# A change to a kernel

A Trainium2 kernel in raw Bass. Each change is traced through the code before it is run; then its result is given, and at the end why.

## The inputs

From the reference program:

~~~python
kernel_name = 'mk_adj_ffn_d2_adj_r2_697c00'
~~~

The reference program's inputs, by name, type and shape:

~~~text
x: float32 [2048, 256]
adj: float32 [2048, 2048]
L0_ffn_gate_w: float32 [64, 256]
L0_ffn_w1: float32 [64, 256, 128]
L0_ffn_w3: float32 [64, 256, 128]
L0_ffn_w2: float32 [64, 128, 256]
L0_ffn_sw1: float32 [256, 256]
L0_ffn_sw3: float32 [256, 256]
L0_ffn_sw2: float32 [256, 256]
L1_gnn_W_sa: float32 [256, 256]
L1_gnn_a_sa: float32 [1, 512]
L1_gnn_W_gcnb: float32 [256, 256]
L1_gnn_b_gcnb: float32 [256]
L1_gnn_Wa: float32 [1, 512]
L1_gnn_ba: float32 [1]
L1_gnn_Wb: float32 [1, 512]
L1_gnn_bb: float32 [1]
L1_ffn_Wg: float32 [256, 8]
L1_ffn_W1: float32 [8, 256, 256]
L1_ffn_b1: float32 [8, 256]
L1_ffn_W2: float32 [8, 256, 256]
L1_ffn_b2: float32 [8, 256]
L1_ffn_gamma: float32 [8, 256]
L1_ffn_beta: float32 [8, 256]
~~~

## The kernel

This version passes the check below. Parts that the changes do not touch are left out, as marked.

~~~python
from contextlib import ExitStack
import concourse.bass as bass
from concourse import mybir
P = 128
N = 2048
D = 256
NT = N // P
DC = D // P
E0, H0, CAP = 64, 128, 512
E1, H1 = 8, 256
TOPK = 2
ROUTE_SCALE = 2.5
EPS = 1e-5
PAIRS = N * TOPK
U = 4
V = 8
T0 = -(-(PAIRS // P + E0 - 1) // U) * U
T1 = PAIRS // P + E1 - 1
# ... lines 19 to 46 left out
def sweep(eng, step, first, lo, hi, last, per, chain=None, links=0):
    for t in range(first, lo):
        step(t, t, 0)
    turns = (hi - lo) // per
    with eng.Fori(0, turns) as i:
        if chain:
            chain.enter(i + 1, links)
        for c in range(lo, lo + per):
            step(per * i + c, c, i)
        if chain:
            chain.leave(turns + 1)
    for t in range(hi, last):
        step(t, t, 0)
def within(t, n):
    return not isinstance(t, int) or 0 <= t < n
def wait(eng, sem, value):
    if not isinstance(value, int) or value > 0:
        eng.wait_ge(sem, value)
def if_more(eng, tiles, rest, sems):
# ... lines 66 to 68 left out
    with eng.Else():
        for signal, value in sems:
            eng.sem_inc(signal, value)
def build(nc, x, adjb, gate, sw13, sw2, moe0, wgnn, wsaT, acol, wab, bab, bgcn, wg1, w1, w2, b1, b2, gamma, beta, out):
    ctx = ExitStack()
    with ctx:
# ... lines 75 to 80 left out
        xn_dram = [dram("xn0_dram", (N, D)), dram("xn1_dram", (N, D))]
        TT = [T0, T1]
# ... lines 83 to 95 left out
        xg = sb("xg", [P, U, D])
# ... lines 97 to 144 left out
        nrm = sb("nrm", [P, 2, P])
        rden = sb("rden", [P, 2])
        srn = sb("srn", [P, NT])
        vab = sb("vab", [P, NT, 2])
        att = sb("att", [P, U, 4])
        spare = rowsQ[:, :, :].rearrange("p t d -> p (t d)")
        lg, sel, rt1 = (spare[:, k * NT * E0:(k + 1) * NT * E0].rearrange("p (t e) -> p t e", e=E0) for k in range(3))
        mx8 = sb("mx8", [P, NT, 8])
        ix8 = sb("ix8", [P, NT, 8], U32)
        ixf = sb("ixf", [P, NT, TOPK])
        onehot = slbc[:, :].rearrange("p (k t e) -> p k t e", k=TOPK, e=E0)
        spare_b = spare[:, 3 * NT * E0:NT * DA].bitcast(BF16)
        cnt = spare_b[:, 0:NT * E0].rearrange("p (t e) -> p t e", e=E0)
        pre = spare_b[:, NT * E0:(2 * NT + 1) * E0].rearrange("p (t e) -> p t e", e=E0)
        tot = sb("tot", [P, 4, E0])
        tot_n = sb("tot_n", [P, E0])
        toti = sb("toti", [P, E0], I32)
        slot = sb("slot", [P, TOPK, NT])
        slot_i = sb("slot_i", [P, TOPK, NT], I32)
        sp_i = sb("sp_i", [P, TOPK, NT], I32)
        sp_f = sb("sp_f", [P, TOPK, NT])
        sq_f = sb("sq_f", [P, TOPK, NT])
        back = sb("back", [P, TOPK, NT], I32)
        wts = sb("wts", [P, TOPK, NT])
        ws = sb("ws", [P, 4, NT])
        et_f = sb("et_f", [P, 1])
        et_i = sb("et_i", [P, 1], I32)
        et_junk = sb("et_junk", [P, E0])
        et_row = [sb("et_row0", [1, T0], I32), sb("et_row1", [1, T1], I32)]
        tiles_i = sb("tiles_i", [1, 1], I32)
        tab = [sb("tab0", [P, T0], I32), sb("tab1", [P, T1], I32)]
        idx_t = sb("idx_t", [P, V, 1], I32)
        tab_f = sb("tab_f", [P, T0])
        tab_n = sb("tab_n", [P, T1])
        pair_tab = sb("pair_tab", [P, T1], I32)
        pair_t = sb("pair_t", [P, V, 1], I32)
        onehot_p = [b[:, :, :].rearrange("p a n -> p (a n)").bitcast(F16)[:, 0:TOPK * N].rearrange("p (k t q) -> p k t q", k=TOPK, q=P)
                    for b in (inc_buf, adj_buf)]
        rows_flat = rowsP[:, :, :].rearrange("p t d -> p (t d)")
        onehot_q = [rows_flat.bitcast(F16)[:, 0:TOPK * NT * T].rearrange("p (k t q) -> p k t q", k=TOPK, q=T) for T in TT]
        backs = [b[:, u, :] for b in (xg, y_sb) for u in range(U)]
        xg1, y1_sb = (adj_buf[:, h, :].rearrange("p (v d) -> p v d", v=V) for h in range(2))
        back4 = [adj_buf[:, 0, :], adj_buf[:, 1, :], w1_rows[:, 0:N], w1_rows[:, N:2 * N]]
# ... lines 188 to 194 stand in the diff
            out_done gb_in w12_in pool_passed waits_passed wcol_ready sc_ready proj_used""".split()
        s = {n: sem(n) for n in names}
        x_in = [sem(f"x_in{i}") for i in range(4)]
        adj4_in = [sem(f"adj4_in{i}") for i in range(4)]
        adj_in = [sem(f"adj_in{i}") for i in range(2)]
        xn_out = [sem(f"xn_out{i}") for i in range(2)]
        m = [{n: sem(f"{n}_{l}") for n in "idx_ready tr_done x_ready h_done th_ready g_ready y_done y_ready wt_ready var_ready sd_ready pair_ready".split()}
             for l in range(2)]
        xg_in = [sem(f"xg_in{i}") for i in range(U)]
        xg_more = [sem(f"xg_more{i}") for i in range(U)]
        wm_in = [sem(f"wm_in{i}") for i in range(U)]
        wm_more = [sem(f"wm_more{i}") for i in range(U)]
        y_more = [sem(f"y_more{i}") for i in range(U)]
        y_out = [sem(f"y_out{i}") for i in range(U)]
        back_in = [sem(f"back_in{i}") for i in range(2 * U)]
        back_used = sem("back_used")
        y1_out = [sem(f"y1_out{i}") for i in range(V)]
        xg1_in = [sem(f"xg1_in{i}") for i in range(V)]
        back4_in = [sem(f"back4_in{i}") for i in range(4)]
        block = ctx.enter_context(nc.Block())
        tiled = [a.rearrange("(t p) d -> t p d", p=P) for a in xn_dram]
        y_tiled = [a.rearrange("(t p) d -> t p d", p=P) for a in y_dram]
        CONSTS = 12
        @block.sync
        def _(sp):
            def load_adj(t, dst, signal):
                sp.dma_start(dst, adjb[bass.ds(t, 1), :, :].rearrange("a p n -> (a p) n")).then_inc(signal, 16)
            load_adj(0, adj4[0], adj4_in[0])
            for q in range(4):
                sp.dma_start(xs[:, 4 * q:4 * q + 4, :], x[4 * q * P:(4 * q + 4) * P, :].rearrange("(t p) d -> p t d", p=P)).then_inc(x_in[q], 16)
            for u in range(1, 4):
                load_adj(u, adj4[u], adj4_in[u])
            for dst, src in ((gate_sb[:, :, :], gate), (sw13_sb[:, :, :], sw13), (sw2_sb[:, :, :], sw2),
                             (wc_sb[:, :, 0:D], wgnn[:, :, 0:D]), (wc_sb[:, :, DA:DA + D], wgnn[:, :, D:2 * D]),
                             (wsaT_sb[:, :, :], wsaT), (acol_sb[:, :, :], acol), (wab_sb[:, :, :], wab),
                             (bab_sb[:, :], bab.partition_broadcast(P)), (bgcn_sb[:, :], bgcn.partition_broadcast(P)),
                             (wg1_sb[:, :, :], wg1), (b1_sb[:, :, :], b1),):
                sp.dma_start(dst, src).then_inc(s["const_in"], 16)
            sp.wait_ge(s["fill_ready"], 1)
            with sp.Fori(MAIN // U, T0 // U) as i:
                sp.dma_start(y_dram[0].rearrange("(i u p) d -> i p u d", u=U, p=P)[bass.ds(i, 1), :, :, :].rearrange("a p u d -> (a p) u d"),
                             xg[:, :, :]).then_inc(s["filled"], 16)
            def store_row(layer, t, c):
                half = c % 2
                sp.wait_ge(s["ln_ready"], 2 * NT * layer + t + 1)
                sp.dma_start(tiled[layer][bass.ds(t, 1), :, :].rearrange("a p n -> (a p) n"), xn_t[:, half, :]).then_inc(xn_out[half], 16)
            def loads_and_rows(t, c, i):
                if within(t + 4, NT):
                    sp.wait_ge(s["inc_ready"], t + 1)
                    load_adj(t + 4, adj4[c % 4], adj4_in[c % 4])
                if within(t - 3, NT):
                    store_row(0, t - 3, c - 3)
            sweep(sp, loads_and_rows, 0, 4, NT - 4, NT + 3, 4)
# ... lines 248 to 252 left out
            def load_w(t, u, loads):
                e = sp.value_load(et_row[0][0:1, bass.ds(t, 1)], min_val=0, max_val=E0 - 1)
                sp.dma_start(wm[:, u, :], moe0[bass.ds(e, 1), :, :].rearrange("a p n -> (a p) n")).then_inc(loads[u], 16)
            def store_y(layer, t, u, stores):
                sp.wait_ge(m[layer]["y_ready"], t + 1)
                sp.dma_start(y_tiled[layer][bass.ds(t, 1), :, :].rearrange("a p n -> (a p) n"), y_sb[:, u, :]).then_inc(stores[u], 16)
# ... lines 259 to 274 left out
            sp.wait_ge(s["inc_ready"], NT)
            for half in range(2):
                load_adj(half, adj_buf[:, half, :], adj_in[half])
            def loads_and_rows1(t, c, i):
                if within(t + 2, NT):
# ... lines 280 to 282 left out
                if within(t - 2, NT):
                    store_row(1, t - 2, c - 2)
            sweep(sp, loads_and_rows1, 0, 2, NT - 2, NT, 2)
            sp.wait_ge(s["pe_done"], NT)
            sp.dma_start(gam_bc, gamma.rearrange("e d -> (e d)").partition_broadcast(P).rearrange("p (e d) -> p e d", e=E1)).then_inc(s["gb_in"], 16)
            sp.dma_start(bet_bc, beta.rearrange("e d -> (e d)").partition_broadcast(P).rearrange("p (e d) -> p e d", e=E1)).then_inc(s["gb_in"], 16)
            sp.dma_start(b2_sb, b2.rearrange("(a e) d -> a e d", a=1)).then_inc(s["gb_in"], 16)
            for t in range(NT - 2, NT):
                store_row(1, t, t)
            routed(1)
            for v in range(V):
                sp.wait_ge(y1_out[v], 16 * len(range(v, T1, V)))
            for q in range(4):
                for k in range(TOPK):
                    sp.dma_start(back4[q].rearrange("p (k t d) -> p k t d", k=TOPK, d=D)[:, k],
                                 y_dram[1].rearrange("(k q t p) d -> k q p t d", k=TOPK, q=4, p=P)[k, q]).then_inc(back4_in[q], 16)
            with sp.Fori(0, NT) as i:
                sp.wait_ge(s["x3_done"], NT + i + 1)
                sp.dma_start(out.rearrange("(t p) d -> t p d", p=P)[bass.ds(i, 1), :, :].rearrange("a p n -> (a p) n"),
                             xs[:, bass.ds(i, 1), :].rearrange("p a d -> p (a d)")).then_inc(s["out_done"], 16)
            sp.wait_ge(s["out_done"], 16 * NT)
        @block.gpsimd
        def _(pool):
            own = Chain(pool, s["pool_ch"])
            own.link(pool.memset(ident[:, :], 0.0))
            own.link(pool.memset(tri_b[:, :], 1.0))
            own.link(pool.affine_select(out=ident[:, :], in_=ident[:, :], compare_op=ALU.not_equal, fill=1.0, base=0,
                                        pattern=[[-1, P]], channel_multiplier=1))
            own.link(pool.affine_select(out=tri_b[:, :], in_=tri_b[:, :], compare_op=ALU.is_gt, fill=0.0, base=0,
                                        pattern=[[1, P]], channel_multiplier=-1))
            own.link(pool.memset(ones_b[:, :], 1.0))
            own.link(pool.memset(ones_e[:, :], 1.0))
            own.link(pool.memset(ones_f[:, :], 1.0))
            own.link(pool.iota(iota_e[:, :], pattern=[[1, P]], base=0, channel_multiplier=0, allow_small_or_imprecise_dtypes=True))
            own.link(pool.iota(tile_no[:, :], pattern=[[0, 1]], base=0, channel_multiplier=1, allow_small_or_imprecise_dtypes=True))
            own.link(pool.iota(token_no[:, :], pattern=[[P, NT]], base=1, channel_multiplier=1, allow_small_or_imprecise_dtypes=True))
            own.link(pool.memset(eps_sb[:, :], EPS))
            pool.sem_inc(s["consts"], 1)
            own.link(pool.tensor_copy(iota_h[:, :], iota_e[:, :]))
            pool.tensor_copy(token_h[:, :], token_no[:, :]).then_inc(s["halves"], 1)
            pool.memset(xg[:, :, :], 0.0).then_inc(s["fill_ready"], 1)
            def add_adj(t, u):
                half = u % 2
                pool.wait_ge(s["head_ready"], t + 1)
                pool.tensor_tensor(inc_buf[:, half, :], inc_buf[:, half, :], adj4[u], ALU.add).then_inc(s["inc_ready"], 1)
# ... lines 328 to 341 stand in the diff
                    pool.wait_ge(xn_out[half], 16 * (NT // 2) * (layer + 1))
                for u in range(V if layer else U):
                    gather_rows(layer, u, u, False, xg1_in if layer else xg_in)
                if layer == 0:
                    with pool.Fori(1, MAIN // U) as i:
                        for u in range(U):
# ... lines 348 to 354 stand in the diff
                                        in_=y1_sb[:, u, :], in_offset=None,
                                        bounds_check=PAIRS - 1, oob_is_err=False).then_inc(y1_out[u], 16)
            def gather_results():
                for u in range(U):
                    pool.wait_ge(y_out[u], 16 * (MAIN // U))
                n = 0
                for t in range(NT):
                    for k in range(TOPK):
                        if n >= 2 * U:
                            pool.wait_ge(back_used, n - 2 * U + 1)
                        pool.indirect_dma_start(out=backs[n % (2 * U)], out_offset=None, in_=y_dram[0],
                                                in_offset=bass.IndirectOffsetOnAxis(ap=back[:, k, t:t + 1], axis=0)).then_inc(back_in[n % (2 * U)], 16)
                        n += 1
            pool.wait_ge(s["filled"], 16 * (T0 - MAIN) // U)
            gather_tiles(0)
            def gather_more():
                with pool.Fori(MAIN // U, T0 // U) as i:
                    for u in range(U):
                        gather_rows(0, U * i + u, u, True, xg_more)
                for q in y_more:
                    pool.wait_ge(q, 16 * (T0 - MAIN) // U)
            pool.wait_ge(s["rt_ready"], 1)
            pool.wait_ge(m[0]["tr_done"], MAIN)
            if_more(pool, tiles_i[0:1, 0:1], gather_more, [(m[0]["idx_ready"], T0 - MAIN), (s["pool_passed"], T0 - MAIN)])
            gather_results()
            gather_tiles(1)
# ... lines 381 to 387 stand in the diff
        @block.scalar
        def _(act):
            act.wait_ge(s["consts"], 1)
            def sqrt_var(n):
                act.wait_ge(s["stats_ready"], n)
                act.activation(rstd[:, :], mv[:, :, 1], ACT.Sqrt, bias=eps_sb[:, 0:1]).then_inc(s["rstd_ready"], 1)
            def sqrt_count(t, half, reused):
                act.wait_ge(s["count_done"], t + 1)
                if reused:
                    wait(act, s["head_ready"], t - 1)
                act.activation(nrm[:, half, :], bank[half][:, 0:P], ACT.Sqrt).then_inc(s["nrm_ready"], 1)
            def sqrt_row(g, c):
                act.wait_ge(s["stats_ready"], g + 2)
                act.activation(rsl[:, c % 2:c % 2 + 1], mvl[:, c % 2, 1:2], ACT.Sqrt, bias=eps_sb[:, 0:1]).then_inc(s["rstd_ready"], 1)
            def copy_T(g, t, half, full):
                act.wait_ge(s["tr_done"], g + 2)
                wait(act, s["proj_done"], g)
                src = bank[4 + half][:, 0:D].rearrange("p (c n) -> p c n", c=DC)
                if full:
                    act.activation(xT[:, :, bass.ds(t * P, P)], src, ACT.Copy)
                act.activation(xT_t[:, half, :, :], src, ACT.Copy).then_inc(s["xts_ready"], 1)
            act.sem_inc(s["proj_done"], 1)
            def aggregation_step(t, c, i):
                if within(t + 1, NT):
                    sqrt_count(t + 1, (c + 1) % 2, c >= 1)
                if within(t - 2, NT):
                    sqrt_row(t - 2, c)
                if within(t - 4, NT):
                    copy_T(t - 4, t - 4, c % 2, True)
            sqrt_count(0, 0, False)
            sqrt_var(1)
            sweep(act, aggregation_step, 0, 6, NT - 2, NT + 4, 2)
            act.dma_start(w1_sb[:, :, :], w1.rearrange("e p n -> p e n")).then_inc(s["w12_in"], 16)
            act.dma_start(w2_sb[:, :, :], w2.rearrange("e p n -> p e n")).then_inc(s["w12_in"], 16)
            act.wait_ge(s["proj_done"], NT + 1)
            act.activation(lg[:, 0:NT // 2, :], bank[6][:, :].rearrange("p (t e) -> p t e", e=E0), ACT.Copy).then_inc(s["lg_ready"], 1)
            act.activation(lg[:, NT // 2:NT, :], bank[7][:, :].rearrange("p (t e) -> p t e", e=E0), ACT.Copy).then_inc(s["lg_ready"], 1)
            act.wait_ge(s["sc_ready"], 1)
            act.activation(ws[:, 0:2, :], mx8[:, :, 0:TOPK].rearrange("p t k -> p k t"), ACT.Exp, scale=-1.0).then_inc(s["w0_ready"], 1)
            def shared_tanh(c):
                for h in range(2):
                    act.wait_ge(s["sh_h"], 2 * c + h + 1)
                    if c:
                        act.wait_ge(s["sh_g"], 2 * (c - 1) + h + 1)
# ... lines 432 to 434 left out
            def copy_x(layer, t, half, reused):
                act.wait_ge(m[layer]["tr_done"], t + 1)
                if reused:
                    act.wait_ge(m[layer]["h_done"], t - 1)
                act.activation(xT_t[:, half, :, :], bank[half][:, 0:D].rearrange("p (c n) -> p c n", c=DC), ACT.Copy).then_inc(m[layer]["x_ready"], 1)
            def tanh_z(t, half, reused):
                act.wait_ge(m[0]["h_done"], t + 1)
                if reused:
                    wait(act, m[0]["g_ready"], t - 1)
# ... lines 444 to 493 left out
            def gates(t, half):
                act.wait_ge(s["pa_done"], t + 1)
                wait(act, s["o_ready"], t)
                for k in range(2):
                    act.activation(att[:, half, k:k + 1], bank[2 + half][:, D + k:D + k + 1], ACT.Tanh, scale=0.5,
                                   bias=vab[:, bass.ds(t, 1), k]).then_inc(s["at_t"], 1)
            def tanh_o(t, half):
                act.wait_ge(s["o_ready"], t + 1)
                wait(act, s["x3_done"], t)
# ... lines 503 to 505 left out
            def attention_step(t, c, i):
                if within(t + 2, NT):
                    exp_e(t + 2)
                if within(t - 3, NT):
                    copy_T(2 * NT + t - 3, t - 3, (c + 1) % 2, False)
                if within(t, NT):
                    gates(t, c % 2)
                    tanh_o(t, c % 2)
                if within(t - 1, NT):
                    sqrt_row(2 * NT + t - 1, c - 1)
            sweep(act, attention_step, 0, 4, NT - 2, NT + 3, 2)
# ... lines 517 to 520 left out
            def copy_w1(t, half, reused):
                e = act.value_load(et_row[1][0:1, bass.ds(t, 1)], min_val=0, max_val=E1 - 1)
                if reused:
                    act.wait_ge(m[1]["h_done"], t - 1)
                act.activation(w1_t[:, half, :], w1_sb[:, bass.ds(e, 1), :].rearrange("p a n -> p (a n)"), ACT.Copy).then_inc(m[1]["wt_ready"], 1)
            def relu_h(t, half, reused):
                e = act.value_load(et_row[1][0:1, bass.ds(t, 1)], min_val=0, max_val=E1 - 1)
                act.wait_ge(m[1]["h_done"], t + 1)
                if reused:
                    wait(act, m[1]["y_done"], t - 1)
                for c in range(DC):
                    act.activation(g_t[:, half, c, :], bank[2 + half][:, c * P:(c + 1) * P], ACT.Relu,
                                   bias=b1_sb[:, bass.ds(e, 1), c]).then_inc(m[1]["g_ready"], 1)
# ... lines 534 to 537 left out
            act.wait_ge(s["const_in"], 16 * CONSTS)
# ... lines 539 to 541 left out
            def expert_step1(t, c, i):
                if within(t + 1, T1):
                    copy_w1(t + 1, (c + 1) % 2, c >= 1)
                    copy_x(1, t + 1, (c + 1) % 2, c >= 1)
                if within(t, T1):
                    relu_h(t, c % 2, True)
                if within(t - 3, T1):
                    sd_y(t - 3, (c - 3) % U)
            sweep(act, expert_step1, 0, 4, T1 // V * V - 4, T1 + 3, V)
        @block.vector
        def _(dve):
            own = Chain(dve, s["dve"])
            link = own.link
            dve.sem_inc(s["tr_done"], 1)
            dve.wait_ge(s["consts"], 1)
            def normalise(dst, t):
                return dve.tensor_scalar(dst, xs[:, t, :], mv[:, t, 0:1], rstd[:, t:t + 1], ALU.subtract, ALU.mult)
            def mask_adj(t, turn, u):
                dve.wait_ge(adj4_in[u], 16 * turn + 16)
                wait(dve, s["count_done"], t - 1)
                dve.tensor_scalar(mask[:, u % 2, :], adj4[u], 0.0, None, ALU.is_gt).then_inc(s["mask_ready"], 1)
# ... lines 563 to 572 left out
            def heads(t, u, reused):
                half = u % 2
                dve.wait_ge(s["nrm_ready"], t + 1)
                if reused:
                    wait(dve, s["prod_done"], t - 1)
                link(dve.tensor_scalar(nrm[:, half, :], nrm[:, half, :], 1e-12, None, ALU.max))
                link(dve.reciprocal(nrm[:, half, :], nrm[:, half, :]))
                dve.scalar_tensor_tensor(out=inc_buf[:, half, :].rearrange("p (t i) -> p t i", i=P),
                                         in0=adj4[u].rearrange("p (t i) -> p t i", i=P), scalar=0.0,
                                         in1=nrm[:, half, :].unsqueeze(1).to_broadcast([P, NT, P]),
                                         op0=ALU.is_gt, op1=ALU.mult).then_inc(s["head_ready"], 1)
            def passed():
                dve.sem_inc(s["waits_passed"], 1)
            def statistics(t, half):
                passed()
                link(dve.bn_stats(st6l[:, half, :], xs[:, bass.ds(t, 1), :].rearrange("p a d -> p (a d)")))
                passed()
                dve.bn_aggr(mvl[:, half, :], st6l[:, half, :]).then_inc(s["stats_ready"], 1)
            def normalise_row(g, layer, t, c):
# ... lines 592 to 594 left out
                wait(dve, s["tr_done"], g)
                wait(dve, xn_out[half], 16 * (NT // 2) * layer + 8 * (t - half))
                dve.tensor_scalar(xn_t[:, half, :], xs[:, bass.ds(t, 1), :].rearrange("p a d -> p (a d)"), mvl[:, half, 0:1], rsl[:, half:half + 1],
                                  ALU.subtract, ALU.mult).then_inc(s["ln_ready"], 1)
            def finish_rows(t, half):
                dve.wait_ge(s["prod_done"], t + 1)
                link(dve.reciprocal(rden[:, half:half + 1], bank[2 + half][:, D:D + 1]))
                row = xs[:, bass.ds(t, 1), :].rearrange("p a d -> p (a d)")
                dve.scalar_tensor_tensor(out=row, in0=bank[2 + half][:, 0:D], scalar=rden[:, half:half + 1], in1=row,
                                         op0=ALU.mult, op1=ALU.add).then_inc(s["x1_done"], 1)
                dve.wait_ge(s["x1_done"], t + 1)
# ... lines 606 to 612 left out
            last.then_inc(s["ln0_done"], 1)
            heads(1, 1, False)
            mask_adj(2, 0, 2)
            def aggregation_step(t, c, i):
                if within(t, NT):
                    heads(t, c % 4, True)
                if within(t + 1, NT):
                    mask_adj(t + 1, i + (c + 1) // 4, (c + 1) % 4)
                if within(t - 2, NT):
                    finish_rows(t - 2, c % 2)
                if within(t - 3, NT):
                    normalise_row(t - 3, 0, t - 3, c - 3)
            sweep(dve, aggregation_step, 2, 6, NT - 2, NT + 3, 4, own, 20)
            def choose(layer):
                E, T = (E0, T0) if layer == 0 else (E1, T1)
# ... lines 628 to 635 left out
                dve.sem_inc(s["sc_ready"], 1)
# ... lines 637 to 640 left out
                for k in range(TOPK):
                    last = dve.tensor_tensor(oh[:, k], iota_e[:, 0:E].unsqueeze(1).to_broadcast([P, NT, E]),
# ... lines 643 to 648 left out
                dve.sem_inc(s["cnt_ready"], 1)
            def weigh(layer):
                E = E1 if layer else E0
                dve.wait_ge(s["pos_done"], layer + 1)
                dve.tensor_copy(tot_n[:, 0:E], bank[5][:, 256:256 + E]).then_inc(s["totals_read"], 1)
                dve.wait_ge(s["w0_ready"], layer + 1)
                if layer == 0:
# ... lines 656 to 660 left out
                    for k in range(TOPK):
                        last = dve.scalar_tensor_tensor(out=wts[:, k, :], in0=ws[:, k, :], scalar=ROUTE_SCALE, in1=ws[:, 3, :], op0=ALU.mult, op1=ALU.mult)
# ... lines 663 to 667 left out
            def count_tiles(layer):
                E = E1 if layer else E0
                dve.wait_ge(s["totals_read"], layer + 1)
# ... lines 671 to 686 left out
            def place(layer):
                E = E1 if layer else E0
                oh = onehot[:, :, :, 0:E]
                if layer == 0:
# ... lines 691 to 695 left out
                    for b in range(2):
                        pos = bank[6 + b][:, :].rearrange("p (t e) -> p t e", e=E)
                        h = slice(b * NT // 2, (b + 1) * NT // 2)
                        last = dve.tensor_tensor(rt1[:, h, :], rt1[:, h, :], pos, ALU.add)
# ... lines 700 to 713 left out
            def onehots(layer):
                T = TT[layer]
                dve.wait_ge(s["halves"], 1)
                for k in range(TOPK):
                    last = dve.tensor_tensor(onehot_q[layer][:, k], iota_h[:, 0:T].unsqueeze(1).to_broadcast([P, NT, T]),
# ... lines 719 to 722 left out
                    dve.tensor_tensor(onehot_p[layer][:, k], iota_h[:, :].unsqueeze(1).to_broadcast([P, NT, P]),
                                      sp_h[:, k, :].unsqueeze(2).to_broadcast([P, NT, P]), ALU.is_equal).then_inc(s["oh_ready"], 1)
                if layer == 0:
                    link(dve.tensor_scalar(sq_f[:, :, :], slot[:, :, :], DROPPED, None, ALU.is_lt))
                    link(dve.tensor_tensor(slot[:, :, :], slot[:, :, :], sq_f[:, :, :], ALU.mult))
                    link(dve.tensor_tensor(wts[:, :, :], wts[:, :, :], sq_f[:, :, :], ALU.mult))
                    link(dve.tensor_copy(back[:, :, :], slot[:, :, :]))
            def keep_table(layer):
                dve.wait_ge(s["table_done"], layer + 1)
                T = TT[layer]
                link(dve.tensor_copy(tab_f[:, 0:T], bank[6][:, 0:T]))
                link(dve.scalar_tensor_tensor(out=tab_f[:, 0:T], in0=tab_f[:, 0:T], scalar=-1.0, in1=bank[6][:, T0:T0 + T], op0=ALU.add, op1=ALU.add))
                link(dve.tensor_copy(tab[layer][:, :], tab_f[:, 0:T]))
                link(dve.tensor_scalar(tab[layer][:, :], tab[layer][:, :], N - 1, None, ALU.bitwise_and))
                if layer:
                    link(dve.tensor_scalar(tab_n[:, :], tab_f[:, 0:T], 0.0, NOWHERE, ALU.is_lt, ALU.mult))
                    link(dve.tensor_tensor(tab_n[:, :], tab_n[:, :], tab_f[:, 0:T], ALU.add))
                    link(dve.tensor_scalar(tab_f[:, 0:T], bank[6][:, T0:T0 + T], 0.0, float(N), ALU.is_gt, ALU.mult))
                    link(dve.tensor_tensor(tab_n[:, :], tab_n[:, :], tab_f[:, 0:T], ALU.add))
                    link(dve.tensor_copy(pair_tab[:, :], tab_n[:, :]))
                else:
                    link(dve.memset(rowsP[:, :, D:DA], 1.0))
                dve.sem_inc(s["tab_ready"], 1)
            choose(0)
            def shared_gates(c):
                for h in range(2):
                    dve.wait_ge(s["sh_t"], 2 * c + h + 1)
                    link(dve.scalar_tensor_tensor(out=sav[:, h, :], in0=sth[:, h, :], scalar=1.0, in1=bank[2 * h][:, :], op0=ALU.add, op1=ALU.mult))
                    if c:
                        dve.wait_ge(s["sh_y"], 4 * c)
                    dve.scalar_tensor_tensor(out=sg[:, h, :], in0=bank[2 * h + 1][:, :], scalar=0.5, in1=sav[:, h, :],
                                             op0=ALU.mult, op1=ALU.mult).then_inc(s["sh_g"], 1)
            def shared_add(t):
                dve.wait_ge(s["sh_y"], t + 1)
                dve.tensor_tensor(xs[:, t, :], bank[4 + t % 2][:, 0:D], xs[:, t, :], ALU.add).then_inc(s["sh_x"], 1)
            shared_gates(0)
            weigh(0)
            shared_add(0)
            shared_add(1)
            count_tiles(0)
            shared_add(2)
            shared_add(3)
            place(0)
            shared_gates(1)
# ... lines 767 to 776 stand in the diff
                if reused:
                    wait(dve, m[0]["y_done"], t - 1)
                dve.scalar_tensor_tensor(out=g_t[:, half, 0, :], in0=bank[2 + half][:, P:2 * P], scalar=0.5, in1=av[:, half, 0:P],
                                         op0=ALU.mult, op1=ALU.mult).then_inc(m[0]["g_ready"], 1)
            def copy_y(stores, t, u, turn):
                dve.wait_ge(m[0]["y_done"], t + 1)
                wait(dve, stores[u], 16 * turn)
                dve.tensor_copy(y_sb[:, u, :], bank[4 + u % 2][:, 0:D]).then_inc(m[0]["y_ready"], 1)
            def gated(first, n):
                stores = y_more if first else y_out
                gate_h(first, 0, first > 0)
                gate_h(first + 1, 1, first > 0)
                copy_y(stores, first, 0, 0)
                gate_h(first + 2, 0, True)
                copy_y(stores, first + 1, 1, 0)
                turns = (n - 4) // U
                def step(t, u, turn):
                    gate_h(t, u % 2, True)
                    copy_y(stores, t - 1, (u - 1) % U, turn)
                def some(i):
                    for j in range(U):
                        step(first + U * i + 3 + j, (3 + j) % U, i + (j >= 2))
                rolled(dve, turns, some, own, U)
                for t in range(first + U * turns + 3, first + n):
                    gate_h(t, t % 2, True)
                    copy_y(stores, t - 1, (t - 1) % U, (t - 1 - first) // U)
                copy_y(stores, first + n - 1, (n - 1) % U, (n - 1) // U)
            gated(0, MAIN)
            dve.wait_ge(s["rt_ready"], 1)
            for q in y_out:
                dve.wait_ge(q, 16 * MAIN // U)
            if_more(dve, tiles_i[0:1, 0:1], lambda: gated(MAIN, T0 - MAIN),
                    [(m[0]["g_ready"], T0 - MAIN), (m[0]["y_ready"], T0 - MAIN), (s["dve"], T0 - MAIN)])
            shared_gates(3)
            dve.wait_ge(s["const_in"], 16 * CONSTS)
            dve.wait_ge(s["wcol_ready"], DC)
            link(dve.tensor_copy(slw[:, :, :], wc_sb[:, :, D:D + 1].to_broadcast([P, DC, P])))
            link(dve.tensor_copy(wc_sb[:, :, DA + D:2 * DA], wab_sb[:, :, 0:2]))
            link(dve.tensor_copy(wv_sb[:, :, :], wab_sb[:, :, 2:4]))
            link(dve.tensor_scalar(half_bab[:, :], bab_sb[:, :], 0.5, None, ALU.mult))
            dve.sem_inc(s["gnn_in"], 1)
            def combine(t):
                for k in range(TOPK):
                    n = TOPK * t + k
# ... lines 821 to 824 left out
            def norm_t(t):
                dve.wait_ge(s["rstd_ready"], 1 + NT + t + 1)
                link(dve.reciprocal(rstd[:, t:t + 1], rstd[:, t:t + 1]))
                dve.wait_ge(s["tr_done"], NT + t)
# ... lines 829 to 844 left out
            def exponents(t):
                v = lambda a: a.rearrange("p (t i) -> p t i", i=P)
                link(dve.tensor_tensor(v(negs[:, :]), slbc[:, bass.ds(t * P, P)].unsqueeze(1).to_broadcast([P, NT, P]),
                                       srn[:, :].unsqueeze(2).to_broadcast([P, NT, P]), ALU.add))
                dve.scalar_tensor_tensor(out=negs[:, :], in0=negs[:, :], scalar=0.01, in1=negs[:, :], op0=ALU.mult, op1=ALU.min).then_inc(s["e_neg"], 1)
            def attention(t, turn, half, reused):
                dve.wait_ge(s["e_exp"], t + 1)
                dve.wait_ge(adj_in[half], 16 * turn + 16)
                if reused:
# ... lines 854 to 866 left out
                dve.scalar_tensor_tensor(out=av[:, half, :], in0=bank[half][:, 0:D], scalar=att[:, half, 2:3], in1=av[:, half, :],
                                         op0=ALU.mult, op1=ALU.add).then_inc(s["o_ready"], 1)
            def add_nodes(t, half):
                dve.wait_ge(s["o_t"], t + 1)
                row = xs[:, bass.ds(t, 1), :].rearrange("p a d -> p (a d)")
                link(dve.scalar_tensor_tensor(out=row, in0=th[:, half, :], scalar=0.5, in1=row, op0=ALU.mult, op1=ALU.add))
                dve.tensor_scalar(row, row, 0.5, None, ALU.add).then_inc(s["x3_done"], 1)
                dve.wait_ge(s["x3_done"], t + 1)
                statistics(t, half)
            dve.wait_ge(s["slbc_ready"], 4)
            exponents(0)
            attention(0, 0, 0, False)
            exponents(1)
            attention(1, 0, 1, False)
            exponents(2)
            finish_nodes(0, 0)
            def attention_step(t, c, i):
                if within(t + 1, NT):
                    attention(t + 1, i + (c + 1) // 2, (c + 1) % 2, True)
                if within(t + 2, NT):
                    exponents(t + 2)
                if within(t - 1, NT):
                    add_nodes(t - 1, (c - 1) % 2)
                if within(t - 2, NT):
                    normalise_row(2 * NT + t - 2, 1, t - 2, c)
                if within(t, NT):
                    finish_nodes(t, c % 2)
            sweep(dve, attention_step, 1, 3, NT - 3, NT + 2, 2, own, 20)
            choose(1)
            weigh(1)
            count_tiles(1)
            place(1)
            onehots(1)
            keep_table(1)
            dve.wait_ge(s["et_in"], 32)
            dve.wait_ge(s["gb_in"], 48)
            def expert_step1(t, c, i):
                u, w, v = c % U, (c - 2) % U, (c - 2) % V
                if within(t - 2, T1):
                    e = dve.value_load(et_row[1][0:1, bass.ds(t - 2, 1)], min_val=0, max_val=E1 - 1)
                    dve.wait_ge(m[1]["sd_ready"], t - 1)
                    link(dve.reciprocal(att[:, w, 1:2], att[:, w, 0:1]))
                    wait(dve, y1_out[v], 16 * (i + (c - 2) // V))
                    normed = dve.tensor_scalar(y1_sb[:, v, :], bank[4 + w][:, 0:D], mvl[:, w, 0:1], att[:, w, 1:2], ALU.subtract, ALU.mult)
# ... lines 911 to 916 stand in the diff
                    dve.bn_stats(st6l[:, c % 2, :], bank[4 + u][:, 0:D]).then_inc(s["st_y"], 1)
                if within(t - 2, T1):
                    dve.wait_ge(s["scaled"], t - 1)
                    dve.tensor_tensor(y1_sb[:, v, :], y1_sb[:, v, :], bet_bc[:, bass.ds(e, 1), :].rearrange("p a d -> p (a d)"), ALU.add).then_inc(m[1]["y_ready"], 1)
                if within(t, T1):
# ... lines 922 to 928 stand in the diff
                for k in range(TOPK):
                    for j in range(4):
                        t = 4 * q + j
                        last = dve.scalar_tensor_tensor(out=xs[:, t, :], in0=rows[:, k, j, :], scalar=wts[:, k, t:t + 1], in1=xs[:, t, :],
                                                        op0=ALU.mult, op1=ALU.add)
                        if k:
                            last.then_inc(s["x3_done"], 1)
                    if k == 0:
                        link(last)
        @block.tensor
        def _(pe):
            pe.wait_ge(s["consts"], 1)
            def count(t, half, reused):
                pe.wait_ge(s["mask_ready"], t + 1)
                if reused:
                    pe.wait_ge(s["nrm_ready"], t - 1)
                for j in range(NT):
                    last = pe.matmul(bank[half][:, 0:P], ones_b[:, :], mask[:, half, j * P:(j + 1) * P], start=(j == 0), stop=(j == NT - 1))
                last.then_inc(s["count_done"], 1)
            def product(ready, t, half, lhs, rhs, cols, dst, done):
                pe.wait_ge(ready, t + 1)
                for j in range(NT):
                    last = pe.matmul(dst[:, 0:cols], lhs[:, half, j * P:(j + 1) * P], rhs[:, j, 0:cols], start=(j == 0), stop=(j == NT - 1))
                last.then_inc(done, 1)
            def aggregate(t, half, reused):
                if reused:
                    wait(pe, s["x1_done"], t - 1)
                product(s["inc_ready"], t, half, inc_buf, rowsP, D + 1, bank[2 + half], s["prod_done"])
            count(0, 0, False)
            count(1, 1, False)
            pe.wait_ge(s["const_in"], 16 * CONSTS)
            pe.wait_ge(s["ln0_done"], 1)
            aggregate(0, 0, False)
            def transposes(g, half):
                pe.wait_ge(s["ln_ready"], g + 1)
                for c in range(DC):
                    last = pe.transpose(bank[4 + half][:, c * P:(c + 1) * P], xn_t[:, half, c * P:(c + 1) * P], ident[:, :])
                last.then_inc(s["tr_done"], 1)
            def logits(phase, t, half, w, dst):
                g = NT * phase + t
                pe.wait_ge(s["xts_ready"], g + 1)
                for c in range(DC):
                    last = pe.matmul(dst, xT_t[:, half, c, :], w[:, c, :], start=(c == 0), stop=(c == DC - 1))
                last.then_inc(s["proj_done"], 1)
            def aggregation_step(t, c, i):
                if within(t + 1, NT):
                    count(t + 1, (c + 1) % 2, c >= 1)
                if within(t, NT):
                    aggregate(t, c % 2, True)
                if within(t - 3, NT):
                    transposes(t - 3, (c - 3) % 2)
                if within(t - 4, NT):
                    logits(0, t - 4, c % 2, gate_sb, banks67[:, bass.ds((t - 4) * E0, E0)])
            sweep(pe, aggregation_step, 1, 5, NT - 1, NT + 4, 2)
# ... lines 983 to 1015 left out
            for c in range(3):
# ... lines 1017 to 1022 left out
                if c == 0:
                    pe.wait_ge(s["totals_read"], 1)
# ... lines 1025 to 1030 left out
            def tr_x(layer, loads, rows, t, half, turn, reused):
                pe.wait_ge(loads, 16 * turn + 16)
                if reused:
                    wait(pe, m[layer]["x_ready"], t - 1)
                for c in range(DC):
                    last = pe.transpose(bank[half][:, c * P:(c + 1) * P], rows[:, c * P:(c + 1) * P], ident[:, :])
                last.then_inc(m[layer]["tr_done"], 1)
            def hidden0(loads, t, u, turn, reused):
# ... lines 1039 to 1041 left out
                if reused:
                    wait(pe, m[0]["g_ready"], t - 1)
# ... lines 1044 to 1054 left out
            def tr_x0(loads, t, u, turn, reused):
                tr_x(0, loads[u], xg[:, u, :], t, u % 2, turn, reused)
            def experts0(first, n):
                later, b = first > 0, first // U
                loads, weights = (xg_more, wm_more) if later else (xg_in, wm_in)
# ... lines 1060 to 1082 left out
            if_more(pe, tiles_i[0:1, 0:1], lambda: experts0(MAIN, T0 - MAIN),
                    [(m[0][q], T0 - MAIN) for q in ("tr_done", "h_done", "y_done")])
# ... lines 1085 to 1122 left out
            def attend(t, turn, half, reused):
                if reused:
# ... lines 1125 to 1130 left out
            def attention_step(t, c, i):
                if within(t, NT):
                    attend(t, i + c // 2, c % 2, c >= 2)
                if within(t - 2, NT):
                    transposes(2 * NT + t - 2, c % 2)
                if within(t - 3, NT):
                    logits(2, t - 3, (c - 3) % 2, wg1_sb, bank[6][:, bass.ds((t - 3) * E1, E1)])
            sweep(pe, attention_step, 0, 4, NT, NT + 3, 2)
            positions(1, E1, [bank[7]], bank[5])
            fill_table(1)
            def hidden1(t, u, reused):
# ... lines 1142 to 1144 left out
                if reused:
                    wait(pe, m[1]["g_ready"], 2 * t - 2)
# ... lines 1147 to 1151 left out
            def down1(t, u):
                half = u % 2
                e = pe.value_load(et_row[1][0:1, bass.ds(t, 1)], min_val=0, max_val=E1 - 1)
                pe.wait_ge(m[1]["g_ready"], 2 * t + 2)
                if not isinstance(t, int) or t >= U:
                    wait(pe, m[1]["y_ready"], t - U + 1)
                for k in range(DC):
                    pe.matmul(bank[4 + u][:, 0:D], g_t[:, half, k, :], w2_sb[:, bass.ds(e, 1), k * D:(k + 1) * D].rearrange("p a d -> p (a d)"), start=(k == 0), stop=False)
                pe.matmul(bank[4 + u][:, 0:D], ones_f[0:1, :], b2_sb[0:1, bass.ds(e, 1), :].rearrange("p a d -> p (a d)"), start=False, stop=True).then_inc(m[1]["y_done"], 1)
# ... lines 1161 to 1163 left out
            def expert_step1(t, c, i):
                if within(t + 1, T1):
                    tr_x(1, xg1_in[(c + 1) % V], xg1[:, (c + 1) % V, :], t + 1, (c + 1) % 2, i + (c + 1) // V, c >= 1)
                if within(t, T1):
                    hidden1(t, c % U, c >= 2)
                if within(t - 1, T1):
                    down1(t - 1, (c - 1) % U)
            sweep(pe, expert_step1, -1, V - 1, T1 // V * V - 1, T1 + 1, V)
def kernel(x, adj, L0_ffn_gate_w, L0_ffn_w1, L0_ffn_w3, L0_ffn_w2, L0_ffn_sw1, L0_ffn_sw3, L0_ffn_sw2, L1_gnn_W_sa, L1_gnn_a_sa,
# ... lines 1173 to 1185 left out
    columns = np.concatenate([wa[:, :D], wb[:, :D], wa[:, D:], wb[:, D:]], axis=0).T
    arrays = {
# ... lines 1188 to 1190 left out
        "sw13": np.concatenate([chunked(L0_ffn_sw1), chunked(L0_ffn_sw3)], axis=2),
        "sw2": chunked(L0_ffn_sw2),
        "moe0": np.concatenate([per_expert(L0_ffn_w1), per_expert(L0_ffn_w3), per_expert(L0_ffn_w2)], axis=2),
        "wgnn": np.concatenate([chunked(L1_gnn_W_sa), chunked(L1_gnn_W_gcnb)], axis=2),
# ... lines 1195 to 1214 left out
~~~

## The check

Each version is built for the chip and then run in the instruction-level simulator with its race detector on. The run must end, and the outputs must be finite and agree with the reference within bounds. A version can fail by a data race, a semaphore race, a deadlock, NaN or inf, wrong values, a read of memory that it has not written, or a refusal by the build. The simulator fills memory that was never written with NaN and refuses most reads of bytes that still belong to an earlier tile.

## Change 1, to the kernel above

~~~diff
--- before.py
+++ after.py
@@ -188,7 +188,7 @@
         bank = [ctx.enter_context(nc.psum_tensor(f"bank{i}", [P, 512], F32)) for i in range(6)]
         banks67 = ctx.enter_context(nc.psum_tensor("banks67", [P, 1024], F32))
         bank += [banks67[:, 0:512], banks67[:, 512:1024]]
-        names = """totals_read halves ln0_done scaled st_y fill_ready filled const_in consts mask_ready count_done nrm_ready head_ready inc_ready adj_free prod_done x1_done
+        names = """idx1_ready totals_read halves ln0_done scaled st_y fill_ready filled const_in consts mask_ready count_done nrm_ready head_ready inc_ready adj_free prod_done x1_done
             dve pool_ch stats_ready rstd_ready ln_ready tr_done xts_ready xT_ready proj_done gnn_in
             lg_ready cnt_ready pos_done rt_ready  oh_ready table_done tab_ready et_in sh_h sh_t sh_g sh_y sh_x
             w0_ready slw_ready slbc_done slbc_ready e_neg e_exp e_ready pa_done pe_done at_z at_t o_ready o_t x3_done
@@ -328,14 +328,16 @@
             with pool.Fori(0, NT // 4) as i:
                 for u in range(4):
                     add_adj(4 * i + u, u)
-            def gather_rows(layer, t, u, wait, signals=xg_in):
-                if wait:
-                    pool.wait_ge(m[layer]["tr_done"], t - (V if layer else U) + 1)
+            def gather(layer, u, signals):
+                pool.indirect_dma_start(out=(xg1 if layer else xg)[:, u, :], out_offset=None, in_=xn_dram[layer],
+                                        in_offset=bass.IndirectOffsetOnAxis(ap=idx_t[:, u, 0:1], axis=0)).then_inc(signals[u], 16)
+            def gather_rows(layer, t, u, reused, signals=xg_in):
+                if reused:
+                    pool.wait_ge(m[layer]["tr_done"], t - U + 1)
                 pool.tensor_copy(idx_t[:, u, :], tab[layer][:, bass.ds(t, 1)]).then_inc(m[layer]["idx_ready"], 1)
                 pool.wait_ge(m[layer]["idx_ready"], t + 1)
                 pool.sem_inc(s["pool_passed"], 1)
-                pool.indirect_dma_start(out=(xg1 if layer else xg)[:, u, :], out_offset=None, in_=xn_dram[layer],
-                                        in_offset=bass.IndirectOffsetOnAxis(ap=idx_t[:, u, 0:1], axis=0)).then_inc(signals[u], 16)
+                gather(layer, u, signals)
             def gather_tiles(layer):
                 pool.wait_ge(s["tab_ready"], layer + 1)
                 for half in range(2):
@@ -348,7 +350,6 @@
                             gather_rows(layer, U * i + u, u, True)
             def scatter_results(t, u):
                 pool.wait_ge(m[1]["y_ready"], t + 1)
-                pool.tensor_copy(pair_t[:, u, :], pair_tab[:, bass.ds(t, 1)]).then_inc(m[1]["pair_ready"], 1)
                 pool.wait_ge(m[1]["pair_ready"], t + 1)
                 pool.sem_inc(s["pool_passed"], 1)
                 pool.indirect_dma_start(out=y_dram[1], out_offset=bass.IndirectOffsetOnAxis(ap=pair_t[:, u, 0:1], axis=0),
@@ -381,7 +382,9 @@
             LAG = 8
             def expert_step1(t, c, i):
                 if within(t, T1):
-                    gather_rows(1, t, c % V, True, xg1_in)
+                    pool.wait_ge(s["idx1_ready"], t - V + 1)
+                    pool.sem_inc(s["pool_passed"], 1)
+                    gather(1, c % V, xg1_in)
                 if within(t - LAG, T1):
                     scatter_results(t - LAG, (c - LAG) % V)
             sweep(pool, expert_step1, V, V, T1 // V * V, T1 + LAG, V)
@@ -767,10 +770,10 @@
             for t in range(4, 8):
                 shared_add(t)
             onehots(0)
+            keep_table(0)
             shared_gates(2)
             for t in range(8, 12):
                 shared_add(t)
-            keep_table(0)
             def gate_h(t, half, reused):
                 dve.wait_ge(m[0]["th_ready"], t + 1)
                 link(dve.scalar_tensor_tensor(out=av[:, half, 0:P], in0=th[:, half, 0:P], scalar=1.0, in1=bank[2 + half][:, 0:P], op0=ALU.add, op1=ALU.mult))
@@ -911,6 +914,7 @@
                     link(normed)
                     scaled = dve.tensor_tensor(y1_sb[:, v, :], y1_sb[:, v, :], gam_bc[:, bass.ds(e, 1), :].rearrange("p a d -> p (a d)"), ALU.mult)
                     scaled.then_inc(s["scaled"], 1)
+                    dve.tensor_copy(pair_t[:, v, :], pair_tab[:, bass.ds(t - 2, 1)]).then_inc(m[1]["pair_ready"], 1)
                 if within(t, T1):
                     dve.wait_ge(m[1]["y_done"], t + 1)
                     passed()
@@ -922,7 +926,9 @@
                     dve.wait_ge(s["st_y"], t + 1)
                     passed()
                     dve.bn_aggr(mvl[:, u, :], st6l[:, c % 2, :]).then_inc(m[1]["var_ready"], 1)
-            sweep(dve, expert_step1, 0, V + 2, T1 // V * V + 2, T1 + 2, V, own, 2 * V)
+                if within(t + V, T1) and within(t, T1):
+                    dve.tensor_copy(idx_t[:, c % V, :], tab[1][:, bass.ds(t + V, 1)]).then_inc(s["idx1_ready"], 1)
+            sweep(dve, expert_step1, 0, V + 2, V + 2 + (T1 - 2 * V - 2) // V * V, T1 + 2, V, own, 2 * V)
             for q in range(4):
                 dve.wait_ge(back4_in[q], 16 * TOPK)
                 rows = back4[q].rearrange("p (k t d) -> p k t d", k=TOPK, d=D)
~~~

### Trace

1. The hunks, in order.
 - Names: a new semaphore `idx1_ready`.
 - Pool gathers: `gather` is split out of `gather_rows`, whose reuse wait becomes `t - U + 1`.
 - `scatter_results`: loses its Pool copy into `pair_t` and keeps both waits.
 - Pool `expert_step1`: waits on `idx1_ready`, then calls `gather(1, c % V, xg1_in)`; it no longer copies into `idx_t` or waits on `tr_done`.
 - DVE: `keep_table(0)` moves ahead of `shared_gates(2)` and `shared_add(8..11)`.
 - DVE `expert_step1`: gains a copy into `pair_t[:, v, :]`.
 - DVE `expert_step1`: gains a copy into `idx_t[:, c % V, :]`, and the sweep's upper bound changes.

2. Constants: PAIRS = 4096, so T0 = ceil(95/4)*4 = 96 and T1 = 32 + 7 = 39; U = 4, V = 8, NT = 16.

3. DVE sweep bounds. The new call has first 0, lo 10, hi = 10 + 21//8*8 = 26, last 41, per 8. That gives static t = 0..9, two turns with t = 8i + c for c = 10..17 (t = 10..25), then static t = 26..40. Every step from 0 to 40 runs once. The old hi was 34, with three turns. A looped step with the new copy would then have reached index 33 + 8 = 41 in a 39-wide `tab[1]`; with 26 the largest looped index is 33.

4. Links. Each step with `t >= 2` links twice (the reciprocal and `normed`), so a turn of 8 makes 16 = 2*V. The two added copies are not links. `leave(turns + 1)` receives the new turn count from `sweep` itself. The Chain class is left out, but its arguments remain consistent with the body.

5. `idx1_ready` count. The guard `within(t + V, T1) and within(t, T1)` is true for static t = 0..9, for every looped t because symbolic values return True, and for t = 26..30. That is 10 + 16 + 5 = 31 increments, filling indices 8..38. Pool's sweep runs t = 8..31 in its loop (three turns of 8) and 32..38 statically, waiting for `t - V + 1` = 1..31. The first trip (t = 8) needs 1, supplied by DVE step 0; the last (t = 38) needs 31, supplied by step 30. Slots agree: DVE writes `c % V` with tile t + 8, and Pool reads `c % V` for that tile.

6. Does DVE overwrite `idx_t` while an earlier gather still reads it? At step t DVE has passed `dve.wait_ge(m[1]["y_done"], t + 1)`. On PE, `down1(t)` follows `g_ready`, which follows `h_done`, and the tile's `tr_x` began with `pe.wait_ge(loads, 16 * turn + 16)` on `xg1_in`. The full count of 16 means that the gather has ended; the Trainium skill's DMA page says that only the full increment shows all data landed. Gather t has therefore finished with slot t % 8 before the overwrite. Slots 0..7 are first written by Pool in `gather_tiles(1)` under `idx_ready`, and the same path orders DVE after them.

7. The removed `tr_done` wait protected `xg1[:, u]`. For gather t, `idx1_ready >= t - 7` means that DVE step t - 8 ran after `y_done` of tile t - 8, which comes after its transposes read `xg1`. At t = 8, slot 0 was read by `tr_x` of tile 0 before `y_done` reached 1. The buffer remains protected transitively.

8. `pair_t`. At step t DVE writes tile t - 2 into slot v = (c - 2) % 8. The line above, `wait(dve, y1_out[v], 16 * (i + (c - 2) // V))`, requires earlier scatters from that slot to be complete. At t = 10 it asks for 16 (tile 0); at t = 18 (c = 10, i = 1), 32; at t = 40 (static), (38//8)*16 = 64, for tiles 6, 14, 22 and 30. `pair_ready` gets one increment per tile, 39 in all, and Pool waits `t + 1`. `pair_tab` comes from linked copies in `keep_table(1)` on the same engine, as does `tab[1]`.

9. Operands: both copies are int32 SBUF to SBUF, [P, 1], on DVE. `tab[1]` is masked to `N - 1`, and `pair_tab` was converted from fp32 values, so the fp32 datapath described in the Trainium skill's VectorE page loses nothing. `scaled` still increments before the new copy, and the later wait on it is unchanged.

10. Can the expert pipeline lock? Pool step t waits for DVE step t - 8, then its scatter of t - 8 needs `y_ready` from DVE step t - 6. That needs `sd_ready` of tile t - 8, issued in ACT step t - 5, whose furthest need is `copy_x` for tile t - 4. It also needs `y1_out` of tile t - 16, scattered at Pool step t - 8. Every gather involved is already issued, since Pool has issued through t. At t = 20 the furthest gather needed is 16. No cycle arises.

11. `gather_rows` with layer 1 is now called only with reused False, from `gather_tiles(1)`. The `- U` form therefore applies only to layer 0, where it equals the old value.

12. The move of `keep_table(0)`. It waits `table_done >= 1`, which needs PE's first `fill_table`, fed by `oh_ready` from `onehots(0)`; that still precedes it on DVE. Could PE need `shared_gates(2)` before filling the table? `shared_gates(1)` and adds 4..7 have run by then, so a fill after PE's second chunk would complete. A fill placed behind work that needs `sh_g` of chunk 2 would hang. The call lies in left-out lines around `for c in range(3):`, so printed lines show no cycle and do not exclude one.

13. Data in that move: `tab_f` and `tab[0]` have no printed use in the skipped gates and adds. The memset of `rowsP` overlays `onehot_q`, whose PE reads end with `table_done`. An earlier `tab_ready` lets Pool gather sooner, but `filled` and `xn_out` still guard `xg` and the DRAM rows. Bank 6 is read only after `table_done`, and the printed shared code uses banks 0 to 5.

14. Weighing: the handover of indices counts out exactly, and its riskiest access, the `idx_t` overwrite, is closed by the `y_done` wait behind `xg1_in`. The only residue is a possible hang from the unseen position of the first table fill; nothing printed establishes it. The forecast is a pass.

Verdict before the run: it passes the check (chance of passing: 73 in 100).

### Result

The version passed the check.

## Why change 1 passed

A near version failed with a semaphore race:

~~~text
SemaphoreRace: DVE (I-5054) increments semaphore 186:idx_ready_1 from 8 to 9 and is not ordered after Pool (I-1079)'s wait for it >= 4, which can be met by Pool (I-1077) (incremented it to 4) and also by this update: on hardware the wait may pass after either.
~~~

From that version to this one:

~~~diff
--- before.py
+++ after.py
@@ -189,5 +189,5 @@
         banks67 = ctx.enter_context(nc.psum_tensor("banks67", [P, 1024], F32))
         bank += [banks67[:, 0:512], banks67[:, 512:1024]]
-        names = """totals_read halves ln0_done scaled st_y fill_ready filled const_in consts mask_ready count_done nrm_ready head_ready inc_ready adj_free prod_done x1_done
+        names = """idx1_ready totals_read halves ln0_done scaled st_y fill_ready filled const_in consts mask_ready count_done nrm_ready head_ready inc_ready adj_free prod_done x1_done
             dve pool_ch stats_ready rstd_ready ln_ready tr_done xts_ready xT_ready proj_done gnn_in
             lg_ready cnt_ready pos_done rt_ready  oh_ready table_done tab_ready et_in sh_h sh_t sh_g sh_y sh_x
@@ -383,5 +383,5 @@
             def expert_step1(t, c, i):
                 if within(t, T1):
-                    pool.wait_ge(m[1]["idx_ready"], t + 1)
+                    pool.wait_ge(s["idx1_ready"], t - V + 1)
                     pool.sem_inc(s["pool_passed"], 1)
                     gather(1, c % V, xg1_in)
@@ -928,5 +928,5 @@
                     dve.bn_aggr(mvl[:, u, :], st6l[:, c % 2, :]).then_inc(m[1]["var_ready"], 1)
                 if within(t + V, T1) and within(t, T1):
-                    dve.tensor_copy(idx_t[:, c % V, :], tab[1][:, bass.ds(t + V, 1)]).then_inc(m[1]["idx_ready"], 1)
+                    dve.tensor_copy(idx_t[:, c % V, :], tab[1][:, bass.ds(t + V, 1)]).then_inc(s["idx1_ready"], 1)
             sweep(dve, expert_step1, 0, V + 2, V + 2 + (T1 - 2 * V - 2) // V * V, T1 + 2, V, own, 2 * V)
             for q in range(4):
~~~

The change moves the per-tile index copies from Pool to DVE. The risk is in who increments the semaphore that Pool waits on.

In the near version DVE's copy into `idx_t` incremented `m[1]["idx_ready"]`. Pool already raises that semaphore itself for the first V tiles in `gather_rows`, each copy followed by `pool.wait_ge(m[layer]["idx_ready"], t + 1)`. The message names exactly this: DVE takes `idx_ready_1` from 8 to 9 and is not ordered after Pool's wait for 4, which Pool's own increment to 4 is meant to meet. The values show DVE's increment after Pool's eight, yet no order ties it to that earlier wait, so the checker counts both as able to meet it.

Here DVE increments `s["idx1_ready"]`, and Pool waits `pool.wait_ge(s["idx1_ready"], t - V + 1)`. Only DVE raises it: 31 increments for tiles 8 to 38, against waits for 1 to 31. `idx_ready` of layer 1 keeps Pool as its only writer. `pair_ready` has likewise one writer, since Pool's copy was removed.

The slot reuse holds too: DVE writes `idx_t[:, c % V, :]` after `dve.wait_ge(m[1]["y_done"], t + 1)`, which lies behind PE's wait for the full `xg1_in` count of that tile's gather.

On a chip. No chip run of this version is shown, and a pass in the simulator leaves that open.

The trace in hindsight. The forecast was right. Steps 5 and 6 decided it: the count of 31 and the order from the gather through `y_done` to the overwrite. Step 5 counted `idx1_ready` but did not say that a separate name keeps two engines off one semaphore, the point on which the near version failed; step 8 likewise left the single writer of `pair_ready` unsaid. Step 10's claim that `sd_ready` of tile t - 8 is issued in ACT step t - 5 agrees with `sd_y(t - 3, (c - 3) % U)`. Steps 4 and 12 rested on left-out lines, the Chain class and the place of the first `fill_table`; the pass settles in the simulator that moving `keep_table(0)` brings no deadlock.

To carry over. When a copy moves to another engine but the old engine still makes the first few increments of its semaphore, check whether the new engine's increments are ordered after each earlier wait on it. A separate semaphore, with its waits rebased to start at 1, removes that question.
